# A change to a kernel

A Trainium2 kernel in raw Bass. Each change is traced through the code before it is run; then its result is given, and at the end why.

## The inputs

From the reference program:

~~~python
kernel_name = 'mk_prb_d1_jaxref_r4_476f96'
~~~

The reference program's inputs, by name, type and shape:

~~~text
L0_attn_u: float32 [1, 2048, 512]
L0_attn_in_proj_w: float32 [2320, 512]
L0_attn_conv_w: float32 [1280, 4]
L0_attn_conv_b: float32 [1280]
L0_attn_dt_bias: float32 [16]
L0_attn_A_log: float32 [16]
L0_attn_D_skip: float32 [16]
L0_attn_norm_w: float32 [1024]
L0_attn_out_proj_w: float32 [512, 1024]
L0_ffn_w_gate_router: float32 [8, 512]
L0_ffn_w_gate_proj: float32 [8, 192, 512]
L0_ffn_w_up_proj: float32 [8, 192, 512]
L0_ffn_w_down_proj: float32 [8, 512, 192]
~~~

## The kernel

This version passes the check below. Parts that the changes do not touch are left out, as marked.

~~~python
from contextlib import ExitStack
import concourse.bass as bass
from concourse import mybir
ALU = mybir.AluOpType
ACT = mybir.ActivationFunctionType
AX = mybir.AxisListType
F32 = mybir.dt.float32
F32R = mybir.dt.float32r
BF16 = mybir.dt.bfloat16
U32 = mybir.dt.uint32
I32 = mybir.dt.int32
P = 128
TOKENS, D = 2048, 512
KD = D // P
INNER, STATE, HEADS, HD, TAPS = 1024, 128, 16, 64, 4
XB = INNER // P
CB = XB + 2
E, F = 8, 192
FH = F // 2
T = TOKENS // P
G = T // 2
GT = 2 * P
C = HEADS + E
J = 2 * T + E
# ... lines 25 to 31 left out
class Area:
    def __init__(self, nc, start, end):
        self.nc, self.at, self.end = nc, start, end
    def __call__(self, name, shape, dt=F32):
        size = SIZES[dt]
        for n in shape[1:]:
            size *= n
        at, self.at = self.at, self.at + (size + 31) // 32 * 32
        assert self.at <= self.end, (name, self.at, self.end)
        return self.nc.alloc_sbuf_tensor_at(name, shape, dt, offset=at)
def block(nc, x, w_in, w_dtr, w_out, conv_w, conv_b, dt_bias, a_log, d_skip, norm_w,
          w_gu, w_down, ident_in, tri_in, stri_in, row_in, part_in, out):
    ctx = ExitStack()
    with ctx:
        def sem(name):
            return ctx.enter_context(nc.semaphore(name))
# ... lines 48 to 50 left out
        xth_d = dram("xth_d", (G, P, KD, GT))
        xtl_d = dram("xtl_d", (G, P, KD, GT))
        cs_d = dram("cs_d", (T, HEADS, P))
        y_d = dram("y_d", (J * P, D))
        start = (nc.sbuf_base + 63) // 32 * 32
        top = nc.sbuf_usable_end // 32 * 32
        weights_size = E * (KD * 2 * F + 2 * D) * 2 * 4
        lasting = Area(nc, start, top)
        ident = lasting("ident", [P, P])
        tri = lasting("tri", [P, P])
        cs_tok = lasting("cs_tok", [P, T, HEADS])
        dt_tok = lasting("dt_tok", [P, T, HEADS])
        slot_u = lasting("slot_u", [P, 2, T], U32)
        prob = lasting("prob", [P, 2, T])
# ... lines 65 to 74 left out
        win_stage = Area(nc, lasting.at, top)("win_stage", [P, KD - 1, (CB + XB) * P])
        slice_size = (CB + XB) * P * 4
        stage_in = sem("stage_in")
        front_done = sem("front_done")
        with nc.Block() as engines:
            front_parts = front(nc, Area(nc, lasting.at, top - weights_size), sem, x, w_dtr, dt_bias, a_log,
                                w_gu, w_down, ident_in, tri_in, stri_in, row_in, part_in, xn_d, xth_d, xtl_d, cs_d,
                                ident, tri, cs_tok, dt_tok, slot_u, prob, idx, eidx, guh, gul, dh, dl, odd_stage, front_done)
            expert_parts = experts(nc, Area(nc, lasting.at + PRE * slice_size, top - weights_size), sem, w_in, win_stage, stage_in,
                                   xn_d, y_d, ident, idx, eidx, guh, gul, dh, dl, front_done)
            for name in ("sync", "gpsimd", "scalar", "vector", "tensor"):
                def both(eng, name=name):
                    front_parts[name](eng)
# ... lines 88 to 94 stand in the diff
def by_twos(eng, n, body):
    body(0, 0, 0)
    with eng.Fori(0, (n - 2) // 2) as i:
        body(i * 2 + 1, 1, i)
        body(i * 2 + 2, 0, i + 1)
    body(n - 1, 1, (n - 1) // 2)
def static(i, *values):
    return isinstance(i, int) and i in values
def front(nc, area, sem, x, w_dtr_in, dt_bias, a_log, w_gu, w_down, ident_in, tri_in, stri_in, row_in, part_in,
# ... lines 104 to 106 left out
        sb = area
# ... lines 108 to 110 left out
        part = sb("part", [P, 1])
# ... lines 112 to 125 left out
        over = Area(nc, area.at, area.end)
# ... lines 127 to 136 left out
        sums = [over(f"sums{i}", [P, T, E], BF16) for i in range(2)]
# ... lines 138 to 165 left out
        w_in = [sem(f"ew_in{i}") for i in range(2)]
        w_hi = sem("ew_hi")
        w_lo = sem("ew_lo")
# ... lines 169 to 215 left out
            def body(q, par, r):
                if not static(q, NQ - 1):
                    if not static(q, 0):
                        sp.wait_ge(xn_out, q * 16)
                    sp.dma_start(xin[1 - par][:, :, :], xr[q + 1]).then_inc(x_in[1 - par], 16)
                sp.wait_ge(xn_done, q + 1)
                sp.dma_start(xnr[q], xin[par][:, :, :]).then_inc(xn_out, 16)
                sp.wait_ge(lo_done, q * 2 + 2 + 2)
                sp.dma_start(xth_d[q], xth[par][:, :, :].bitcast(F32)).then_inc(xt_out[par], 16)
                sp.dma_start(xtl_d[q], xtl[par][:, :, :].bitcast(F32)).then_inc(xt_out[par], 16)
# ... lines 226 to 239 left out
            def body(q, par, r):
                pool.wait_ge(mv_done, q + 1)
                pool.tensor_tensor(rstd[:, :], veps[:, :], nhalf[:, :], ALU.pow).then_inc(rstd_done, 1)
                if not static(q, 0, NQ - 1):
                    pool.wait_ge(w_lo, q * 2)
                    pool.dma_start(gur[1 - par][:, :, :], w_gu[q + 1]).then_inc(w_in[1 - par], 16)
                    pool.dma_start(dr[1 - par][:, :, :], w_down[q + 1]).then_inc(w_in[1 - par], 16)
# ... lines 247 to 456 left out
            def body(q, par, r):
                pe.wait_ge(xn_done, q + 1)
                for j in range(2):
                    pe.wait_ge(lo_done, q * 2 + j + 1)
                    for k in range(KD):
                        tr = pe.transpose(pt[j][:, k, :], xin[par][:, j, k * P:(k + 1) * P], ident[:, :])
                    tr.then_inc(tr_done, 1)
                if not static(q, 0):
                    project(q - 1, 1 - par)
# ... lines 466 to 492 left out
def experts(nc, area, sem, w_in, win_stage, stage_in, xn_d, y_d, ident, idx, eidx, guh, gul, dh, dl, front_done):
    with ExitStack() as ctx:
        sb = area
# ... lines 496 to 513 left out
        xg_in = [sem(f"xg_in{i}") for i in range(2)]
        xtr = sem("xtr")
# ... lines 516 to 532 left out
            def body(j, par, r):
                sp.wait_ge(y_done, j + 1 + CR)
                sp.dma_start(y_t[j], yo[par][:, :]).then_inc(y_out[par], 16)
# ... lines 536 to 542 left out
            def body(j, par, r):
                pool.wait_ge(xtr, j + CR - 1) if not static(j, 0) else None
                pool.tensor_copy(ic[par][:, :], idx[:, bass.ds(j, 1)]).then_inc(ic_done, 1)
                pool.wait_ge(ic_done, j + 1)
                pool.sem_inc(ic_ready, 1)
                pool.indirect_dma_start(xg[par][:, :], None, xn_d,
                                        bass.IndirectOffsetOnAxis(ap=ic[par][:, 0:1], axis=0)).then_inc(xg_in[par], 16)
# ... lines 550 to 572 left out
        def vector(dve):
# ... lines 574 to 585 left out
            def body(j, par, r):
# ... lines 587 to 590 left out
                dve.wait_ge(htr, j) if not static(j, 0) else None
# ... lines 592 to 595 left out
                dve.tensor_tensor(hl[par][:, :, :], ph[par][:, :, :], hh[par][:, :, :].bitcast(F32),
                                  ALU.subtract).then_inc(h_lo, 1)
            low(0, 0)
            by_twos(dve, J, body)
        def tensor(pe):
            pe.sem_inc(xtr, CR)
            pe.sem_inc(down, CR)
            pe.wait_ge(front_done, 1)
            def turn(j, par, r):
                pe.wait_ge(xg_in[par], r * 16 + 16)
                pe.wait_ge(x_lo, j - 1 + CR) if not static(j, 0) else None
                for k in range(KD):
                    tr = pe.transpose(px[par][:, k, :], xg[par][:, k * P:(k + 1) * P], ident[:, :])
                tr.then_inc(xtr, 1)
            def of(ww, e, k):
                return ww[:, bass.ds(e, 1), k, :].rearrange("p e n -> p (e n)")
            def gate_up(j, par, e):
# ... lines 613 to 619 left out
                mm.then_inc(gu, 1)
            def down_product(j, par, e):
                pe.wait_ge(h_lo, j + 3)
                pe.wait_ge(y_done, j - 1 + CR) if not static(j, 0) else None
# ... lines 624 to 628 left out
                mm.then_inc(down, 1)
            def turn_hidden(j, par):
                pe.wait_ge(h_done, j + 3)
                pe.wait_ge(h_lo, j + 1)
                for k in range(2):
                    tr = pe.transpose(ph[par][:, k, :], h[:, k * FH:(k + 1) * FH], ident[:, :])
                tr.then_inc(htr, 1)
            def expert_of(j):
                return pe.value_load(eidx[0:1, bass.ds(j, 1)], min_val=0, max_val=E - 1)
            def body(j, par, r):
                gate_up(j, par, expert_of(j))
                if not static(j, J - 1):
                    turn(j + 1, 1 - par, r + par)
                if not static(j, 0):
                    down_product(j - 1, 1 - par, expert_of(j - 1))
                turn_hidden(j, par)
            turn(0, 0, 0)
# ... lines 646 to 663 stand in the diff
        conv_w = sb("conv_w", [P, CB, TAPS])
        conv_b = sb("conv_b", [P, CB])
        d_skip = sb("d_skip", [P, XB])
# ... lines 667 to 692 stand in the diff
        ya = [sb(f"ya{i}", [P, D]) for i in range(2)]
# ... lines 694 to 701 stand in the diff
        pk = pb("pk", [P, 4, P])
        po = pb("po", [P, D])
        w_in_s = [sem(f"w_in_s{k}") for k in range(PRE, KD)]
        w_hi = sem("w_hi")
        w_lo = sem("w_lo")
# ... lines 707 to 714 stand in the diff
        sidx_done = sem("sidx_done")
        sidx_ready = sem("sidx_ready")
        pw_done = sem("pw_done")
        ra_done = sem("ra_done")
        in_full = sem("in_full")
        inx_free = sem("inx_free")
        tz_done = sem("tz_done")
        inz_free = sem("inz_free")
        halo = sem("halo")
        tap = sem("tap")
        ctap = sem("ctap")
        txd = sem("txd")
        xs_done = sem("xs_done")
        btr = sem("btr")
        btok_done = sem("btok_done")
        xtr = sem("xtr_m")
        xdt_done = sem("xdt_done")
        cst_done = sem("cst_done")
        dsub = sem("dsub")
        dec_done = sem("dec_done")
        seg = sem("seg")
        me = sem("me")
        e2_done = sem("e2_done")
        cbt = sem("cbt")
        cbm_done = sem("cbm_done")
        m_done = sem("m_done")
        xdd_done = sem("xdd_done")
        st = sem("st")
        yoff = sem("yoff")
        ydiag = sem("ydiag")
        ye = sem("ye")
        yd = sem("yd")
        cdec = sem("cdec")
        cadd = sem("cadd")
        yadd = sem("yadd")
        ygate = sem("ygate")
        ysqd = sem("ysqd")
# ... lines 752 to 754 left out
        var_done = sem("var_done")
        rstd_done = sem("rstd_done_m")
# ... lines 757 to 788 stand in the diff
                                 cs_d[t][half * XB:(half + 1) * XB, :].unsqueeze(0).broadcast_to([HD, XB, P])
                                 ).then_inc(e2_in, 16)
# ... lines 791 to 818 stand in the diff
        def _(pool):
            for s in (yadd, ygate, xdd_done, cdec, rstd_done):
                pool.sem_inc(s, CR)
# ... lines 822 to 849 stand in the diff
                                     ).then_inc(sidx_done, 1)
                    pool.wait_ge(sidx_done, t + 1)
                    pool.sem_inc(sidx_ready, 1)
# ... lines 853 to 862 stand in the diff
                    pool.tensor_tensor(y[:, :, :], y[:, :, :], e2[:, :, :], ALU.add).then_inc(yadd, 1)
                    pool.wait_ge(yadd, t + 1 + CR)
                    pool.wait_ge(inz_free, g * NZ + NZ + CR)
# ... lines 866 to 940 stand in the diff
            for s in (inx_free, btok_done, dec_done, me, e2_done, ysqd):
                act.sem_inc(s, CR)
# ... lines 943 to 980 stand in the diff
        def _(dve):
            for s in (inz_free, xs_done, xdt_done, cbm_done, m_done, ye, yd, cadd, var_done, o_done, ctap, res_done):
                dve.sem_inc(s, CR)
            dve.sem_inc(o_out, 16)
            dve.memset(ones[:, :], 1.0).then_inc(prep, 1)
            dve.memset(carry[:, :, :, :], 0.0).then_inc(prep, 1)
# ... lines 987 to 1016 stand in the diff
                        dve.tensor_tensor(
                            xdt[:, 4 * half:4 * half + 4, :, :],
                            pxb[half][:, :, :].rearrange("p b (a d) -> p b a d", a=2),
                            dt_tok[:, bass.ds(t, 1), :].rearrange("p t (a b) -> p (t b) a", a=2)
                            [:, 4 * half:4 * half + 4, :].unsqueeze(3).broadcast_to([P, 4, 2, HD]),
# ... lines 1022 to 1072 stand in the diff
                dve.wait_ge(o_out, t * 16 + 16)
# ... lines 1074 to 1088 stand in the diff
                for b in range(XB):
# ... lines 1090 to 1122 stand in the diff
                            cols = carry[:, 4 * half + b, :, :].rearrange("p a d -> p (a d)")
                            mm = pe.matmul(py[0][:, b, :], cols, xs[par][:, XB + 1, tok], start=True, stop=True)
                        mm.then_inc(yoff, 1)
                    def diag(half):
                        pe.wait_ge(yd, t * 2 + half + CR)
# ... lines 1128 to 1151 stand in the diff
    import concourse.bacc as bacc
    from concourse.bass_utils import run_bass_kernel_spmd as run
    a = {k: np.ascontiguousarray(v) for k, v in inputs.items()}
    w = a["L0_attn_in_proj_w"]
    zw, xw, dtw = w[:INNER], w[INNER:INNER + CB * P], w[INNER + CB * P:]
# ... lines 1157 to 1194 left out
~~~

## The check

Each version is built for the chip and then run in the instruction-level simulator with its race detector on. The run must end, and the outputs must be finite and agree with the reference within bounds. A version can fail by a data race, a semaphore race, a deadlock, NaN or inf, wrong values, a read of memory that it has not written, or a refusal by the build. The simulator fills memory that was never written with NaN and refuses most reads of bytes that still belong to an earlier tile.

## Change 1, to the kernel above

~~~diff
--- before.py
+++ after.py
@@ -88,7 +88,7 @@
                     expert_parts[name](eng)
                 {"sync": engines.sync, "gpsimd": engines.gpsimd, "scalar": engines.scalar,
                  "vector": engines.vector, "tensor": engines.tensor}[name](both)
-        mamba(nc, Area(nc, lasting.at + (KD - 1) * slice_size, top), win_stage, stage_in, sem, x, w_in, w_out, conv_w, conv_b, d_skip,
+        mamba(nc, Area(nc, lasting.at + (KD - 1) * slice_size, top), lasting.at, win_stage, stage_in, sem, x, w_in, w_out, conv_w, conv_b, d_skip,
               norm_w, xth_d, xtl_d, cs_d, y_d, ident, tri, cs_tok, dt_tok, slot_u, prob, out)
 PRE = 2
 CR = 1
@@ -646,18 +646,26 @@
             by_twos(pe, J, body)
             down_product(J - 1, 1, expert_of(J - 1))
         return {"sync": sync, "gpsimd": gpsimd, "scalar": scalar, "vector": vector, "tensor": tensor}
-def mamba(nc, area, win_stage, stage_in, sem, x, w_in, w_out_in, conv_w_in, conv_b_in, d_skip_in, norm_w_in,
+def mamba(nc, area, stage_at, win_stage, stage_in, sem, x, w_in, w_out_in, conv_w_in, conv_b_in, d_skip_in, norm_w_in,
           xth_d, xtl_d, cs_d, y_d, ident, tri, cs_tok, dt_tok, slot_u, prob, out):
     NX, NZ = CB // 2, XB // 2
-    NP = NX + NZ
-    PAIRS = ((0, 1, 2, 3, 4), (5, 6, 7, 8))
+    PAIRS = ((True, 0), (True, 1), (True, 2), (False, 0), (True, 3), (True, 4), (False, 1), (False, 2), (False, 3))
+    NP = len(PAIRS)
+    assert NP == NX + NZ
+    TAKEN = ((0, 1, 2, 3), (4, 5, 6, 7, 8))
     with ExitStack() as ctx:
         sb = area
         def pb(name, shape):
             return ctx.enter_context(nc.psum_tensor(name, shape, F32))
-        flat = win_stage[:, :, :].rearrange("p k n -> p (k n)")
-        sizes = (HEADS * P, INNER, INNER, INNER, INNER)
-        starts = [sum(sizes[:n]) for n in range(len(sizes))]
+        wlast = sb("wlast", [P, (CB + XB) * P])
+        wraw = [win_stage[:, k, :] for k in range(KD - 1)] + [wlast[:, :]]
+        over = Area(nc, stage_at, sb.at)
+        m = [over(f"m{i}", [P, HEADS, P]) for i in range(2)]
+        xdt = over("xdt", [P, XB, 2, HD])
+        xdd = over("xdd", [P, XB, 2, HD])
+        y = over("y", [P, XB, P])
+        ysq = over("ysq", [P, XB, P])
+        xl1 = over("xl1", [P, KD, GT], F32R)
         wh = sb("wh", [P, KD, (CB + XB) * P], F32R)
         wl = sb("wl", [P, KD, (CB + XB) * P], F32R)
         wo = sb("wo", [P, XB, D])
@@ -667,26 +675,20 @@
         norm_w = sb("norm_w", [P, XB])
         ones = sb("ones", [P, 1])
         nhalf = sb("nhalf1", [P, 1])
-        xh = sb("xh", [P, KD, GT], F32R)
-        xl = sb("xl", [P, KD, GT], F32R)
+        xh = [sb(f"xh{i}", [P, KD, GT], F32R) for i in range(2)]
+        xl = [sb("xl0", [P, KD, GT], F32R), xl1]
         HALO = TAPS - 1
         raw = sb("raw", [P, CB, HALO + GT])
         xs = [sb(f"xs{i}", [P, CB, GT]) for i in range(2)]
         zs = [sb(f"zs{i}", [P, XB, GT]) for i in range(2)]
         tx = [sb(f"tx{i}", [P, 2, GT]) for i in range(2)]
-        tz = [sb(f"tz{i}", [P, 2, GT]) for i in range(2)]
-        m = flat[:, starts[0]:starts[0] + HEADS * P].rearrange("p (h l) -> p h l", h=HEADS)
         e2 = sb("e2", [P, XB, P])
-        cst = sb("cst", [P, HEADS])
-        dec = sb("dec", [P, HEADS])
-        cd = sb("cd", [P, HEADS])
-        xdt = flat[:, starts[1]:starts[1] + INNER].rearrange("p (b a d) -> p b a d", b=XB, a=2)
-        xdd = flat[:, starts[2]:starts[2] + INNER].rearrange("p (b a d) -> p b a d", b=XB, a=2)
+        cst = [sb(f"cst{i}", [P, HEADS]) for i in range(2)]
+        dec = [sb(f"dec{i}", [P, HEADS]) for i in range(2)]
+        cd = [sb(f"cd{i}", [P, HEADS]) for i in range(2)]
         btok = sb("btok", [P, P])
         cbm = sb("cbm", [P, P])
         carry = sb("carry", [P, XB, 2, HD])
-        y = flat[:, starts[3]:starts[3] + INNER].rearrange("p (b l) -> p b l", b=XB)
-        ysq = flat[:, starts[4]:starts[4] + INNER].rearrange("p (b l) -> p b l", b=XB)
         var = sb("var", [P, 1])
         rstd = sb("rstdy", [P, 1])
         res = sb("res", [P, D])
@@ -694,8 +696,6 @@
         pwt = sb("pwt", [P, 2])
         sidx = sb("sidx", [P, 2], U32)
         o = sb("o", [P, D])
-        wlast = sb("wlast", [P, (CB + XB) * P])
-        wraw = [win_stage[:, k, :] for k in range(KD - 1)] + [wlast[:, :]]
         pi = [pb(f"pi{i}", [P, 2, GT]) for i in range(2)]
         pxb = [pb(f"pxb{i}", [P, 4, P]) for i in range(2)]
         py = [pb(f"py{i}", [P, 4, P]) for i in range(2)]
@@ -707,8 +707,8 @@
         c_in = sem("c_in")
         prep = sem("prep")
         nh_done = sem("nh_done_m")
-        xg_in = sem("xg_in")
-        bc_in = sem("bc_in")
+        xg_in = [sem(f"xt_in{i}") for i in range(2)]
+        bc_in = [sem(f"bc_in{i}") for i in range(2)]
         e2_in = sem("e2_in")
         res_in = sem("res_in")
         ya_in = [sem(f"ya_in{i}") for i in range(2)]
@@ -757,32 +757,24 @@
         res_done = sem("res_done")
         o_done = sem("o_done")
         o_out = sem("o_out")
-        CR = 1
         block = ctx.enter_context(nc.Block())
         out_t = out.rearrange("(t p) d -> t p d", p=P)
         x_t = x.rearrange("(t p) d -> t p d", p=P)
         def groups(eng, body):
-            body(0, 0)
-            with eng.Fori(0, (G - 2) // 2) as i:
-                body(i * 2 + 1, 1)
-                body(i * 2 + 2, 0)
-            body(G - 1, 1)
-        def is_last(g):
-            return isinstance(g, int) and g == G - 1
+            by_twos(eng, G, lambda g, par, r: body(g, par))
         @block.sync
         def _(sp):
             for k in range(PRE, KD):
                 sp.dma_start(wraw[k], w_in[:, k, :]).then_inc(w_in_s[k - PRE], 16)
-            sp.dma_start(wo[:, :, :], w_out_in).then_inc(c_in, 16)
             sp.dma_start(conv_w[:, :, :], conv_w_in).then_inc(c_in, 16)
             sp.dma_start(conv_b[:, :], conv_b_in).then_inc(c_in, 16)
             sp.dma_start(d_skip[:, :], d_skip_in).then_inc(c_in, 16)
             sp.dma_start(norm_w[:, :], norm_w_in).then_inc(c_in, 16)
-            def load_x(g):
-                sp.dma_start(xh[:, :, :].bitcast(F32), xth_d[g]).then_inc(xg_in, 16)
-                sp.dma_start(xl[:, :, :].bitcast(F32), xtl_d[g]).then_inc(xg_in, 16)
-            def load_decays(t):
-                sp.dma_start(m[:, :, :], cs_d[t].unsqueeze(0).broadcast_to([P, HEADS, P])).then_inc(bc_in, 16)
+            def load_x(g, par):
+                sp.dma_start(xh[par][:, :, :].bitcast(F32), xth_d[g]).then_inc(xg_in[par], 16)
+                sp.dma_start(xl[par][:, :, :].bitcast(F32), xtl_d[g]).then_inc(xg_in[par], 16)
+            def load_decays(t, c):
+                sp.dma_start(m[c][:, :, :], cs_d[t].unsqueeze(0).broadcast_to([P, HEADS, P])).then_inc(bc_in[c], 16)
             def load_decays2(t):
                 for half in range(2):
                     sp.dma_start(e2[half * HD:(half + 1) * HD, :, :],
@@ -791,28 +783,32 @@
             def store(t):
                 sp.wait_ge(o_done, t + 1 + CR)
                 sp.dma_start(out_t[t], o[:, :]).then_inc(o_out, 16)
-            load_x(0)
-            load_decays2(0)
-            sp.wait_ge(w_lo, KD - 1)
-            load_decays(0)
-            sp.wait_ge(in_full, NP + CR)
-            load_x(1)
+            load_x(0, 0)
+            sp.dma_start(wo[:, :, :], w_out_in).then_inc(c_in, 16)
+            sp.wait_ge(w_lo, KD)
+            load_decays(0, 0)
+            load_x(1, 1)
             def body(g, par):
                 for c in range(2):
                     t = g * 2 + c
-                    if c == 0 and not (isinstance(g, int) and g in (0, G - 1)):
+                    if not static(t, T - 1):
+                        sp.wait_ge(ydiag, t * 2 + CR)
+                        load_decays(t + 1, 1 - c)
+                    if c == 0 and not static(g, G - 2, G - 1):
                         sp.wait_ge(in_full, g * NP + NP + CR)
-                        load_x(g + 1)
-                    if not (isinstance(t, int) and t == 0):
+                        load_x(g + 2, par)
+                    sp.wait_ge(yadd, t + CR)
+                    load_decays2(t)
+                    if not static(t, 0):
                         store(t - 1)
                     sp.dma_start(res[:, :], x_t[t]).then_inc(res_in, 16)
-                    if is_last(g) and c == 1:
-                        continue
-                    sp.wait_ge(ydiag, t * 2 + 2 + CR)
-                    load_decays(t + 1)
-                    sp.wait_ge(yadd, t + 1 + CR)
-                    load_decays2(t + 1)
-            groups(sp, body)
+            body(0, 0)
+            body(1, 1)
+            with sp.Fori(0, (G - 4) // 2) as i:
+                body(i * 2 + 2, 0)
+                body(i * 2 + 3, 1)
+            body(G - 2, 0)
+            body(G - 1, 1)
             store(T - 1)
             sp.wait_ge(o_out, 16 * T + 16)
         @block.gpsimd
@@ -822,28 +818,29 @@
             pool.sem_inc(tree, 3)
             pool.memset(nhalf[:, :], -0.5).then_inc(nh_done, 1)
             pool.wait_ge(nh_done, 1)
-            def out_parts(t):
+            def sums(t):
                 pool.wait_ge(ysqd, t + 1 + CR)
                 pool.tensor_tensor(ysq[:, 0:4, :], ysq[:, 0:4, :], ysq[:, 4:8, :], ALU.add).then_inc(tree, 1)
                 pool.wait_ge(tree, t * 3 + 4)
                 pool.tensor_tensor(ysq[:, 0:2, :], ysq[:, 0:2, :], ysq[:, 2:4, :], ALU.add).then_inc(tree, 1)
                 pool.wait_ge(tree, t * 3 + 5)
                 pool.tensor_tensor(ysq[:, 0:1, :], ysq[:, 0:1, :], ysq[:, 1:2, :], ALU.add).then_inc(tree, 1)
+            def factor(t):
                 pool.wait_ge(var_done, t + 1 + CR)
                 pool.wait_ge(o_done, t + CR)
                 pool.tensor_tensor(rstd[:, :], var[:, :], nhalf[:, :], ALU.pow).then_inc(rstd_done, 1)
             def body(g, par):
                 for c in range(2):
                     t = g * 2 + c
-                    first = isinstance(t, int) and t == 0
+                    first = static(t, 0)
                     pool.wait_ge(xdt_done, t * 2 + 2 + CR)
                     pool.wait_ge(dec_done, t + 1 + CR)
                     pool.wait_ge(st, t + CR)
                     pool.tensor_tensor(xdd[:, :, :, :], xdt[:, :, :, :],
-                                       dec[:, :].rearrange("p (a b) -> p b a", a=2).unsqueeze(3)
+                                       dec[c][:, :].rearrange("p (a b) -> p b a", a=2).unsqueeze(3)
                                        .broadcast_to([P, XB, 2, HD]), ALU.mult).then_inc(xdd_done, 1)
                     if not first:
-                        out_parts(t - 1)
+                        sums(t - 1)
                     if not first:
                         pool.wait_ge(res_done, t + CR)
                     pool.tensor_copy(sidx[:, :], slot_u[:, :, bass.ds(t, 1)].rearrange("p k t -> p (k t)")
@@ -853,10 +850,12 @@
                     for n in range(2):
                         pool.indirect_dma_start(ya[n][:, :], None, y_d, bass.IndirectOffsetOnAxis(ap=sidx[:, n:n + 1], axis=0)
                                                 ).then_inc(ya_in[n], 16)
+                    if not first:
+                        factor(t - 1)
                     pool.wait_ge(yoff, t * 2 + 2 + CR)
                     pool.wait_ge(cadd, t * 2 + CR)
                     pool.tensor_tensor(carry[:, :, :, :], carry[:, :, :, :],
-                                       cd[:, :].rearrange("p (a b) -> p b a", a=2).unsqueeze(3)
+                                       cd[c][:, :].rearrange("p (a b) -> p b a", a=2).unsqueeze(3)
                                        .broadcast_to([P, XB, 2, HD]), ALU.mult).then_inc(cdec, 1)
                     pool.wait_ge(yd, t * 2 + 2 + CR)
                     pool.wait_ge(ye, t * 2 + 2 + CR)
@@ -866,75 +865,69 @@
                     pool.tensor_tensor(y[:, :, :], y[:, :, :], zs[par][:, :, c * P:(c + 1) * P],
                                        ALU.mult).then_inc(ygate, 1)
             groups(pool, body)
-            out_parts(T - 1)
-        def stage_x_act(act, g, i, par):
-            act.wait_ge(in_full, g * NP + i + 1 + CR)
-            if i == 0:
-                act.wait_ge(ctap, g * (3 * CB) + CR)
-                act.copy(raw[:, :, 0:HALO], raw[:, :, GT:GT + HALO]).then_inc(halo, 1)
-                act.wait_ge(halo, g + 1)
-            act.copy(raw[:, 2 * i:2 * i + 2, HALO:HALO + GT], pi[i % 2][:, :, :]).then_inc(inx_free, 1)
-            act.wait_ge(inx_free, g * NX + i + 1 + CR)
-            for b in (2 * i, 2 * i + 1):
-                act.activation(xs[par][:, b, :], raw[:, b, 0:GT], ACT.Identity, bias=conv_b[:, b:b + 1],
-                               scale=conv_w[:, b, 0:1]).then_inc(tap, 1)
-        def tanh_x_act(act, g, i, par):
-            act.wait_ge(ctap, g * (3 * CB) + 6 * i + 6 + CR)
-            act.wait_ge(xs_done, g * NX + i - 1 + CR) if i >= 2 or not (isinstance(g, int) and g == 0) else None
-            act.activation(tx[i % 2][:, :, :], xs[par][:, 2 * i:2 * i + 2, :], ACT.Tanh).then_inc(txd, 1)
-        def stage_z_act(act, g, i):
-            act.wait_ge(in_full, g * NP + i + 1 + CR)
-            j = i - NX
-            act.wait_ge(inz_free, g * NZ + j - 1 + CR) if j >= 2 or not (isinstance(g, int) and g == 0) else None
-            act.activation(tz[j % 2][:, :, :], pi[i % 2][:, :, :], ACT.Tanh, scale=0.5).then_inc(tz_done, 1)
-        def stage_act(act, g, i, par):
-            if i < NX:
-                stage_x_act(act, g, i, par)
+            sums(T - 1)
+            factor(T - 1)
+        def stage_act(act, g, n, par):
+            convolved, i = PAIRS[n]
+            act.wait_ge(in_full, g * NP + n + 1 + CR)
+            if convolved:
+                if i == 0:
+                    act.wait_ge(ctap, g * (3 * CB) + CR)
+                    act.copy(raw[:, :, 0:HALO], raw[:, :, GT:GT + HALO]).then_inc(halo, 1)
+                    act.wait_ge(halo, g + 1)
+                act.copy(raw[:, 2 * i:2 * i + 2, HALO:HALO + GT], pi[n % 2][:, :, :]).then_inc(inx_free, 1)
+                act.wait_ge(inx_free, g * NX + i + 1 + CR)
+                for b in (2 * i, 2 * i + 1):
+                    act.activation(xs[par][:, b, :], raw[:, b, 0:GT], ACT.Identity, bias=conv_b[:, b:b + 1],
+                                   scale=conv_w[:, b, 0:1]).then_inc(tap, 1)
             else:
-                stage_z_act(act, g, i)
-            if 1 <= i <= NX:
-                tanh_x_act(act, g, i - 1, par)
-        def stage_dve(dve, g, i, par):
-            if i < NX:
+                act.activation(zs[par][:, 2 * i:2 * i + 2, :], pi[n % 2][:, :, :], ACT.Tanh, scale=0.5
+                               ).then_inc(tz_done, 1)
+            convolved, i = PAIRS[n - 1]
+            if n and convolved:
+                act.wait_ge(ctap, g * (3 * CB) + 6 * i + 6 + CR)
+                if i >= 2 or not static(g, 0):
+                    act.wait_ge(xs_done, g * NX + i - 1 + CR)
+                act.activation(tx[i % 2][:, :, :], xs[par][:, 2 * i:2 * i + 2, :], ACT.Tanh).then_inc(txd, 1)
+        def stage_dve(dve, g, n, par):
+            convolved, i = PAIRS[n]
+            if convolved:
                 for k in range(1, TAPS):
                     for b in (2 * i, 2 * i + 1):
-                        n = 6 * i + 2 * (k - 1) + (b - 2 * i)
                         if k == 1:
                             dve.wait_ge(tap, g * CB + b + 1)
                         else:
-                            dve.wait_ge(ctap, g * (3 * CB) + n - 1 + CR)
+                            dve.wait_ge(ctap, g * (3 * CB) + 6 * i + 2 * (k - 1) + (b - 2 * i) - 1 + CR)
                         dve.scalar_tensor_tensor(out=xs[par][:, b, :], in0=raw[:, b, k:k + GT],
                                                  scalar=conv_w[:, b, k:k + 1], in1=xs[par][:, b, :],
                                                  op0=ALU.mult, op1=ALU.add).then_inc(ctap, 1)
             else:
-                j = i - NX
-                dve.wait_ge(tz_done, g * NZ + j + 1)
-                dve.scalar_tensor_tensor(out=zs[par][:, 2 * j:2 * j + 2, :], in0=tz[j % 2][:, :, :], scalar=1.0,
-                                         in1=pi[i % 2][:, :, :], op0=ALU.add, op1=ALU.mult).then_inc(inz_free, 1)
-            if 1 <= i <= NX:
-                j = i - 1
-                dve.wait_ge(txd, g * NX + j + 1)
-                dve.scalar_tensor_tensor(out=xs[par][:, 2 * j:2 * j + 2, :], in0=tx[j % 2][:, :, :], scalar=1.0,
-                                         in1=xs[par][:, 2 * j:2 * j + 2, :], op0=ALU.add,
+                dve.wait_ge(tz_done, g * NZ + i + 1)
+                zz = zs[par][:, 2 * i:2 * i + 2, :]
+                dve.scalar_tensor_tensor(out=zz, in0=zz, scalar=1.0, in1=pi[n % 2][:, :, :],
+                                         op0=ALU.add, op1=ALU.mult).then_inc(inz_free, 1)
+            convolved, i = PAIRS[n - 1]
+            if n and convolved:
+                dve.wait_ge(txd, g * NX + i + 1)
+                xx = xs[par][:, 2 * i:2 * i + 2, :]
+                dve.scalar_tensor_tensor(out=xx, in0=tx[i % 2][:, :, :], scalar=1.0, in1=xx, op0=ALU.add,
                                          op1=ALU.mult).then_inc(xs_done, 1)
-        def stage_pe(pe, g, i):
-            first = isinstance(g, int) and g == 0
-            if i == 0:
-                pe.wait_ge(xg_in, g * 32 + 32)
-            if i < 2:
-                if not first:
-                    pe.wait_ge(inz_free, g * NZ - (i == 1) + CR)
-            elif i - 2 < NX:
-                pe.wait_ge(inx_free, g * NX + i - 1 + CR)
-            else:
-                pe.wait_ge(inz_free, g * NZ + i - 2 - NX + 1 + CR)
+        def stage_pe(pe, g, n, par, r):
+            convolved, i = PAIRS[n]
+            if n == 0:
+                pe.wait_ge(xg_in[par], r * 32 + 32)
+            if n >= 2:
+                conv2, i2 = PAIRS[n - 2]
+                pe.wait_ge(inx_free, g * NX + i2 + 1 + CR) if conv2 else pe.wait_ge(inz_free, g * NZ + i2 + 1 + CR)
+            elif not static(g, 0):
+                pe.wait_ge(inz_free, g * NZ - n + CR)
             for h in range(2):
-                n = 0
-                cols = slice((2 * i + h) * P, (2 * i + h + 1) * P)
-                for ww, xx in ((wh, xh), (wl, xh), (wh, xl)):
+                at = (2 * i + h + (0 if convolved else CB)) * P
+                k3 = 0
+                for ww, xx in ((wh, xh[par]), (wl, xh[par]), (wh, xl[par])):
                     for k in range(KD):
-                        mm = pe.matmul(pi[i % 2][:, h, :], ww[:, k, cols], xx[:, k, :], start=n == 0, stop=n == 11)
-                        n += 1
+                        mm = pe.matmul(pi[n % 2][:, h, :], ww[:, k, at:at + P], xx[:, k, :], start=k3 == 0, stop=k3 == 11)
+                        k3 += 1
             mm.then_inc(in_full, 1)
         @block.scalar
         def _(act):
@@ -943,38 +936,55 @@
             for k in range(KD):
                 act.wait_ge(stage_in, 16 * PRE) if k < PRE else act.wait_ge(w_in_s[k - PRE], 16)
                 act.copy(wh[:, k, :], wraw[k]).then_inc(w_hi, 1)
-            act.wait_ge(prep, 5)
-            for i in range(NP):
-                stage_act(act, 0, i, 0)
+            act.wait_ge(prep, 4)
+            def decay_factors(t, c):
+                act.wait_ge(dsub, t + 1)
+                if not static(t, 0):
+                    act.wait_ge(cdec, t - 1 + CR)
+                act.activation(dec[c][:, :], dec[c][:, :], ACT.Exp)
+                act.activation(cd[c][:, :], m[c][:, :, P - 1], ACT.Exp).then_inc(dec_done, 1)
+                act.wait_ge(dec_done, t + 1 + CR)
+            def kernel_part(t, c, part, parts):
+                for h in range(HEADS * part // parts, HEADS * (part + 1) // parts):
+                    act.activation(m[c][:, h, :], m[c][:, h, :], ACT.Relu, bias=cst[c][:, h:h + 1],
+                                   scale=-1.0).then_inc(seg, 1)
+                if part == parts - 1:
+                    act.wait_ge(seg, t * HEADS + HEADS)
+                    act.activation(m[c][:, :, :], m[c][:, :, :], ACT.Exp, scale=-1.0).then_inc(me, 1)
             def square(t):
                 act.wait_ge(ygate, t + 1 + CR)
                 act.wait_ge(ss, t + CR)
                 act.activation(ysq[:, :, :], y[:, :, :], ACT.Square).then_inc(ysqd, 1)
+            for n in range(NP):
+                stage_act(act, 0, n, 0)
+                if n == 3:
+                    decay_factors(0, 0)
+                if n > 3:
+                    kernel_part(0, 0, n - 4, NP - 4)
             def body(g, par):
                 for c in range(2):
                     t = g * 2 + c
-                    first = isinstance(t, int) and t == 0
+                    taken = TAKEN[c] if not static(g, G - 1) else ()
+                    more = not static(t, T - 1)
                     act.wait_ge(btr, t + 1)
                     act.wait_ge(st, t + CR)
                     act.copy(btok[:, :], pk[:, 0, :]).then_inc(btok_done, 1)
-                    act.wait_ge(dsub, t + 1)
-                    act.wait_ge(xdd_done, t + CR)
-                    act.activation(dec[:, :], dec[:, :], ACT.Exp)
-                    act.wait_ge(cdec, t + CR)
-                    act.activation(cd[:, :], m[:, :, P - 1], ACT.Exp).then_inc(dec_done, 1)
+                    for n in taken[:1]:
+                        stage_act(act, g + 1, n, 1 - par)
                     act.wait_ge(e2_in, t * 32 + 32)
                     act.activation(e2[:, :, :], e2[:, :, :], ACT.Exp).then_inc(e2_done, 1)
-                    if not first:
+                    if more:
+                        decay_factors(t + 1, 1 - c)
+                        kernel_part(t + 1, 1 - c, 0, 4)
+                    if not static(t, 0):
                         square(t - 1)
-                    act.wait_ge(dec_done, t + 1 + CR)
-                    for h in range(HEADS):
-                        act.activation(m[:, h, :], m[:, h, :], ACT.Relu, bias=cst[:, h:h + 1],
-                                       scale=-1.0).then_inc(seg, 1)
-                    act.wait_ge(seg, t * HEADS + HEADS)
-                    act.activation(m[:, :, :], m[:, :, :], ACT.Exp, scale=-1.0).then_inc(me, 1)
-                    if not is_last(g):
-                        for i in PAIRS[c]:
-                            stage_act(act, g + 1, i, 1 - par)
+                    for part in range(1, 4):
+                        for n in taken[part:part + 1]:
+                            stage_act(act, g + 1, n, 1 - par)
+                        if more:
+                            kernel_part(t + 1, 1 - c, part, 4)
+                    for n in taken[4:]:
+                        stage_act(act, g + 1, n, 1 - par)
             groups(act, body)
             square(T - 1)
         @block.vector
@@ -987,30 +997,47 @@
             for k in range(KD):
                 dve.wait_ge(w_hi, k + 1)
                 dve.tensor_tensor(wl[:, k, :], wraw[k], wh[:, k, :].bitcast(F32), ALU.subtract).then_inc(w_lo, 1)
-            dve.memset(raw[:, :, :], 0.0).then_inc(prep, 1)
+            dve.memset(raw[:, :, GT:GT + HALO], 0.0).then_inc(prep, 1)
             dve.wait_ge(c_in, 80)
-            dve.tensor_scalar(conv_w[:, :, :], conv_w[:, :, :], 0.5, None, ALU.mult).then_inc(prep, 1)
+            dve.tensor_scalar(conv_w[:, :, :], conv_w[:, :, :], 0.5, None, ALU.mult)
             dve.tensor_scalar(conv_b[:, :], conv_b[:, :], 0.5, None, ALU.mult).then_inc(prep, 1)
+            def decay_differences(t, g, c):
+                dve.wait_ge(bc_in[c], g * 16 + 16)
+                if not static(t, 0):
+                    dve.wait_ge(me, t - 1 + CR)
+                    dve.wait_ge(xdd_done, t - 1 + CR)
+                dve.tensor_copy(cst[c][:, :], cs_tok[:, bass.ds(t, 1), :].rearrange("p t h -> p (t h)")
+                                ).then_inc(cst_done, 1)
+                dve.wait_ge(cst_done, t + 1)
+                dve.tensor_tensor(dec[c][:, :], m[c][:, :, P - 1], cst[c][:, :], ALU.subtract).then_inc(dsub, 1)
+            for n in range(NP):
+                stage_dve(dve, 0, n, 0)
+                if n == 1:
+                    decay_differences(0, 0, 0)
             for b in range(XB):
                 ins = dve.tensor_scalar(wo[:, b, :], wo[:, b, :], norm_w[:, b:b + 1], 0.5, ALU.mult, ALU.mult)
             ins.then_inc(prep, 1)
-            for i in range(NP):
-                stage_dve(dve, 0, i, 0)
             def body(g, par):
                 for c in range(2):
                     t = g * 2 + c
                     tok = slice(c * P, (c + 1) * P)
-                    first = isinstance(t, int) and t == 0
-                    dve.wait_ge(bc_in, t * 16 + 16)
-                    dve.wait_ge(me, t + CR)
-                    dve.wait_ge(res_done, t + CR)
-                    dve.tensor_copy(pwt[:, :], prob[:, :, bass.ds(t, 1)].rearrange("p k t -> p (k t)")
-                                    ).then_inc(pw_done, 1)
-                    dve.tensor_copy(cst[:, :], cs_tok[:, bass.ds(t, 1), :].rearrange("p t h -> p (t h)")
-                                    ).then_inc(cst_done, 1)
-                    dve.wait_ge(cst_done, t + 1)
-                    dve.wait_ge(xdd_done, t + CR)
-                    dve.tensor_tensor(dec[:, :], m[:, :, P - 1], cst[:, :], ALU.subtract).then_inc(dsub, 1)
+                    first = static(t, 0)
+                    taken = TAKEN[c] if not static(g, G - 1) else ()
+                    def decayed(half):
+                        blocks = slice(4 * half, 4 * half + 4)
+                        dve.wait_ge(yoff, t * 2 + half + 1 + CR)
+                        dve.wait_ge(e2_done, t + 1 + CR)
+                        dve.tensor_tensor(e2[:, blocks, :], py[0][:, :, :], e2[:, blocks, :], ALU.mult).then_inc(ye, 1)
+                    def own(half):
+                        dve.wait_ge(ydiag, t * 2 + half + 1 + CR)
+                        if half == 0:
+                            dve.wait_ge(op, t + CR)
+                            dve.wait_ge(ysqd, t + CR)
+                        for b in range(4 * half, 4 * half + 4):
+                            ins = dve.scalar_tensor_tensor(
+                                out=y[:, b, :], in0=xs[par][:, b, tok], scalar=d_skip[:, b:b + 1],
+                                in1=py[1][:, b - 4 * half, :], op0=ALU.mult, op1=ALU.add)
+                        ins.then_inc(yd, 1)
                     dve.wait_ge(ydiag, t * 2 + CR)
                     for half in range(2):
                         dve.wait_ge(xtr, t * 2 + half + 1)
@@ -1022,51 +1049,50 @@
                             ALU.mult).then_inc(xdt_done, 1)
                     dve.wait_ge(cbt, t + 1)
                     dve.tensor_tensor(cbm[:, :], pk[:, 1, :], tri[:, :], ALU.mult).then_inc(cbm_done, 1)
-                    pairs = PAIRS[c] if not is_last(g) else ()
-                    for i in pairs[:2]:
-                        stage_dve(dve, g + 1, i, 1 - par)
                     dve.wait_ge(me, t + 1 + CR)
                     dve.wait_ge(cbm_done, t + 1 + CR)
-                    dve.tensor_tensor(m[:, :, :], m[:, :, :],
+                    dve.tensor_tensor(m[c][:, :, :], m[c][:, :, :],
                                       cbm[:, :].unsqueeze(1).broadcast_to([P, HEADS, P]), ALU.mult).then_inc(m_done, 1)
+                    if not static(t, T - 1):
+                        decay_differences(t + 1, g + c, 1 - c)
+                    for n in taken[:2]:
+                        stage_dve(dve, g + 1, n, 1 - par)
+                    if not first:
+                        variance(t - 1)
+                    decayed(0)
                     if not first:
                         finish(t - 1)
-                    dve.wait_ge(e2_done, t + 1 + CR)
-                    dve.wait_ge(pw_done, t + 1)
-                    dve.wait_ge(res_in, t * 16 + 16)
-                    dve.wait_ge(ya_in[0], t * 16 + 16)
-                    dve.scalar_tensor_tensor(out=res[:, :], in0=ya[0][:, :], scalar=pwt[:, 0:1], in1=res[:, :],
-                                             op0=ALU.mult, op1=ALU.add).then_inc(ra_done, 1)
-                    for half in range(2):
-                        blocks = slice(4 * half, 4 * half + 4)
-                        dve.wait_ge(yoff, t * 2 + half + 1 + CR)
-                        dve.tensor_tensor(e2[:, blocks, :], py[0][:, :, :], e2[:, blocks, :], ALU.mult).then_inc(ye, 1)
-                        dve.wait_ge(ydiag, t * 2 + half + 1 + CR)
-                        dve.wait_ge(op, t + CR)
-                        dve.wait_ge(ysqd, t + CR)
-                        for b in range(4 * half, 4 * half + 4):
-                            ins = dve.scalar_tensor_tensor(
-                                out=y[:, b, :], in0=xs[par][:, b, tok], scalar=d_skip[:, b:b + 1],
-                                in1=py[1][:, b - 4 * half, :], op0=ALU.mult, op1=ALU.add)
-                        ins.then_inc(yd, 1)
-                        if half == 0:
-                            for i in pairs[2:3]:
-                                stage_dve(dve, g + 1, i, 1 - par)
-                    dve.wait_ge(ra_done, t + 1)
-                    dve.wait_ge(ya_in[1], t * 16 + 16)
-                    dve.scalar_tensor_tensor(out=res[:, :], in0=ya[1][:, :], scalar=pwt[:, 1:2], in1=res[:, :],
-                                             op0=ALU.mult, op1=ALU.add).then_inc(res_done, 1)
+                    decayed(1)
+                    own(0)
+                    for n in taken[2:3]:
+                        stage_dve(dve, g + 1, n, 1 - par)
+                    own(1)
                     dve.wait_ge(cdec, t + 1 + CR)
                     for half in range(2):
                         dve.wait_ge(st, t + 1 + CR)
                         sl = carry[:, 4 * half:4 * half + 4, :, :].rearrange("p b a d -> p (b a d)")
                         dve.tensor_tensor(sl, pxb[half][:, :, :].rearrange("p b l -> p (b l)"), sl,
                                           ALU.add).then_inc(cadd, 1)
-                    for i in pairs[3:]:
-                        stage_dve(dve, g + 1, i, 1 - par)
-            def finish(t):
+                    for n in taken[3:4]:
+                        stage_dve(dve, g + 1, n, 1 - par)
+                    dve.wait_ge(res_done, t + CR)
+                    dve.tensor_copy(pwt[:, :], prob[:, :, bass.ds(t, 1)].rearrange("p k t -> p (k t)")
+                                    ).then_inc(pw_done, 1)
+                    dve.wait_ge(pw_done, t + 1)
+                    dve.wait_ge(res_in, t * 16 + 16)
+                    dve.wait_ge(ya_in[0], t * 16 + 16)
+                    dve.scalar_tensor_tensor(out=res[:, :], in0=ya[0][:, :], scalar=pwt[:, 0:1], in1=res[:, :],
+                                             op0=ALU.mult, op1=ALU.add).then_inc(ra_done, 1)
+                    dve.wait_ge(ra_done, t + 1)
+                    dve.wait_ge(ya_in[1], t * 16 + 16)
+                    dve.scalar_tensor_tensor(out=res[:, :], in0=ya[1][:, :], scalar=pwt[:, 1:2], in1=res[:, :],
+                                             op0=ALU.mult, op1=ALU.add).then_inc(res_done, 1)
+                    for n in taken[4:]:
+                        stage_dve(dve, g + 1, n, 1 - par)
+            def variance(t):
                 dve.wait_ge(ss, t + 1 + CR)
                 dve.tensor_scalar(var[:, :], pk[:, 2, 0:1], 0.25 / INNER, EPS, ALU.mult, ALU.add).then_inc(var_done, 1)
+            def finish(t):
                 dve.wait_ge(rstd_done, t + 1 + CR)
                 dve.wait_ge(op, t + 1 + CR)
                 dve.wait_ge(res_done, t + 1 + CR)
@@ -1074,15 +1100,16 @@
                 dve.scalar_tensor_tensor(out=o[:, :], in0=po[:, :], scalar=rstd[:, 0:1], in1=res[:, :],
                                          op0=ALU.mult, op1=ALU.add).then_inc(o_done, 1)
             groups(dve, body)
+            variance(T - 1)
             finish(T - 1)
         @block.tensor
         def _(pe):
             for s in (in_full, st, yoff, ydiag, op, ss):
                 pe.sem_inc(s, CR)
             pe.wait_ge(w_lo, KD)
-            for i in range(NP):
-                stage_pe(pe, 0, i)
-            pe.wait_ge(prep, 6)
+            for n in range(NP):
+                stage_pe(pe, 0, n, 0, 0)
+            pe.wait_ge(prep, 5)
             def project(t):
                 pe.wait_ge(ygate, t + 1 + CR)
                 pe.wait_ge(o_done, t + CR)
@@ -1090,33 +1117,17 @@
                     mm = pe.matmul(po[:, :], y[:, b, :], wo[:, b, :], start=b == 0, stop=b == XB - 1)
                 mm.then_inc(op, 1)
                 pe.wait_ge(tree, t * 3 + 6)
-                pe.wait_ge(cbm_done, t + 2 + CR) if not (isinstance(t, int) and t == T - 1) else None
+                if not static(t, T - 1):
+                    pe.wait_ge(cbm_done, t + 2 + CR)
                 pe.matmul(pk[:, 2, 0:1], ysq[:, 0, :], ones[:, :], start=True, stop=True).then_inc(ss, 1)
-            def body(g, par):
+            def body(g, par, r):
                 for c in range(2):
                     t = g * 2 + c
                     tok = slice(c * P, (c + 1) * P)
-                    first = isinstance(t, int) and t == 0
-                    pairs = PAIRS[c] if not is_last(g) else ()
-                    pe.wait_ge(xs_done, g * NX + NX + CR)
-                    pe.wait_ge(var_done, t - 1 + CR) if not first and not (isinstance(t, int) and t == 1) else None
-                    pe.transpose(pk[:, 0, :], xs[par][:, XB, tok], ident[:, :]).then_inc(btr, 1)
-                    pe.wait_ge(cadd, t * 2 + CR)
-                    for half in range(2):
-                        for b in range(4):
-                            tr = pe.transpose(pxb[half][:, b, :], xs[par][:, 4 * half + b, tok], ident[:, :])
-                        tr.then_inc(xtr, 1)
-                    for i in pairs[:1]:
-                        stage_pe(pe, g + 1, i)
-                    pe.wait_ge(btok_done, t + 1 + CR)
-                    pe.matmul(pk[:, 1, :], xs[par][:, XB, tok], xs[par][:, XB + 1, tok], start=True,
-                              stop=True).then_inc(cbt, 1)
-                    for i in pairs[1:2]:
-                        stage_pe(pe, g + 1, i)
-                    if not first:
-                        project(t - 1)
-                    for i in pairs[2:3]:
-                        stage_pe(pe, g + 1, i)
+                    taken = TAKEN[c] if not static(g, G - 1) else ()
+                    def stage(n):
+                        for k in taken[n:n + 1]:
+                            stage_pe(pe, g + 1, k, 1 - par, r + par)
                     def off(half):
                         pe.wait_ge(ye, t * 2 + half + CR)
                         for b in range(4):
@@ -1128,24 +1139,40 @@
                         for b in range(4):
                             for a in range(2):
                                 mm = pe.matmul(py[1][a * HD:(a + 1) * HD, b, :], xdt[:, 4 * half + b, a, :],
-                                               m[:, a * XB + 4 * half + b, :], start=True, stop=True)
+                                               m[c][:, a * XB + 4 * half + b, :], start=True, stop=True)
                         mm.then_inc(ydiag, 1)
+                    pe.wait_ge(xs_done, g * NX + NX + CR)
+                    if not static(t, 0, 1):
+                        pe.wait_ge(var_done, t - 1 + CR)
+                    pe.wait_ge(cbm_done, t + CR)
+                    pe.transpose(pk[:, 0, :], xs[par][:, XB, tok], ident[:, :]).then_inc(btr, 1)
+                    pe.wait_ge(cadd, t * 2 + CR)
+                    for half in range(2):
+                        for b in range(4):
+                            tr = pe.transpose(pxb[half][:, b, :], xs[par][:, 4 * half + b, tok], ident[:, :])
+                        tr.then_inc(xtr, 1)
+                    pe.wait_ge(btok_done, t + 1 + CR)
+                    pe.matmul(pk[:, 1, :], xs[par][:, XB, tok], xs[par][:, XB + 1, tok], start=True,
+                              stop=True).then_inc(cbt, 1)
+                    stage(0)
+                    stage(1)
+                    if not static(t, 0):
+                        project(t - 1)
                     off(0)
+                    stage(2)
+                    off(1)
+                    pe.wait_ge(m_done, t + 1 + CR)
+                    diag(0)
                     pe.wait_ge(xdd_done, t + 1 + CR)
                     for half in range(2):
                         mm = pe.matmul(pxb[half][:, :, :].rearrange("p b l -> p (b l)"), btok[:, :],
                                        xdd[:, 4 * half:4 * half + 4, :, :].rearrange("p b a d -> p (b a d)"),
                                        start=True, stop=True)
                     mm.then_inc(st, 1)
-                    pe.wait_ge(m_done, t + 1 + CR)
-                    diag(0)
-                    for i in pairs[3:4]:
-                        stage_pe(pe, g + 1, i)
-                    off(1)
                     diag(1)
-                    for i in pairs[4:]:
-                        stage_pe(pe, g + 1, i)
-            groups(pe, body)
+                    stage(3)
+                    stage(4)
+            by_twos(pe, G, body)
             project(T - 1)
 def kernel(**inputs):
     import numpy as np
~~~

### Trace

1. Hunks in order.
- The `mamba` call gains `lasting.at`.
- `PAIRS` interleaves convolved and gate pairs; `TAKEN` gives chunk 0 n=0..3 and chunk 1 n=4..8.
- `wlast` moves first in the area; `m0`, `m1`, `xdt`, `xdd`, `y`, `ysq`, `xl1` overlay the staging bytes.
- `xh`, `xl`, `cst`, `dec`, `cd`, `xg_in`, `bc_in` are doubled; `tz` is gone and the tanh lands in `zs`.
- `sync` prefetches x two groups ahead and decays one chunk ahead.
- `gpsimd` splits `out_parts` into `sums` and `factor`.
- `scalar` computes the next chunk's decay kernel in parts.
- `vector` and `tensor` are reordered; `prep` thresholds fall by one.

2. Space of the overlay. One slice is 18*128*4 = 9216 bytes, and four are 36864. The overlay takes 2*8192 + 4*4096 + 4096 = 36864. This fits exactly, and every size is a multiple of 32.

3. Main area in bytes: wlast 9216, wh and wl 73728, wo 16384, small constants 352, xh 8192, xl0 4096, raw 10368, xs 20480, zs 16384, tx 4096, e2 4096, cst/dec/cd 384, btok and cbm 1024, carry 4096, var and rstd 64, res 2048, ya 4096, pwt and sidx 64, o 2048. The sum is 181216, or 208864 with the three slices below it. The old set was 192 bytes smaller (tz 4096 gone, one xh 4096 added, three small pairs added). The printed lasting tensors add 3328 (idx and eidx perhaps 320), giving about 212512 against about 208 KiB. The base and lines 65 to 74 are not shown, so a small risk remains.

4. Are staging bytes overwritten while still read? `m[0]` and `xl[1]` are loaded after `sp.wait_ge(w_lo, KD)`. `w_lo` comes from the vector read of `wraw[k]`, itself after `w_hi` from the scalar read. Both readers are finished. `m[1]` follows on the same queue. `xdt` needs `xtr` from a tensor engine that waited `w_lo`; `xdd`, `y` and `ysq` follow from it.

5. `prep`: ones 1, carry 2, raw halo 3, conv_b 4, wo 5. The scalar engine waits 4 and the tensor engine 5. `conv_w` lost its increment, but the conv_b instruction follows it on VectorE, which the Trainium skill calls strict FIFO (VectorE page's neighbour, "TensorE: Matmul & The Clock Gate"). Only columns 256..258 of `raw` are cleared; the scalar engine copies them to 0..2 and fills 3..258, so every column read is written.

6. x buffers. Prologue loads groups 0 and 1. The sync body g loads g+2 into `par` after `in_full >= 9g+10`, that is, all nine products of group g. G = 8: bodies 0, 1, loop 2..5, then 6 and 7, which load nothing. The tensor wait uses `r + par`: from g=0 it is 0 (32), from g=1 it is 1 (64), from g=6, r=3, it is 3 (128). Each is correct, and no second load shares a semaphore with an unmet wait.

7. `pi` banks. n=2 waits for conv 0, n=5 for the gate pair 0 (n=3), n=8 for gate pair 1 (n=6). At the next group n=0 asks `inz_free >= 4g+1` (n=8 freed) and n=1 one less (n=7 freed). For gate pairs the scalar read precedes the vector read through `tz_done`. Weight columns start at CB*P for gates, the old position.

8. Does the tanh into `zs[1-par]` overrun the pool's read at t = 2g-1? The first gate pair is n=3, emitted at part 3, after `square(t - 1)` waited `ygate >= t+1`. That wait closes it. For `xs[1-par]`, n=0 comes earlier, before the square: it needs `in_full`, whose product follows `cadd >= 2t+1` on the tensor engine; `cadd` of t-1 follows the vector engine's `own(1)`, and the tensor engine's own reads precede. Ordered.

9. Doubled decays. `load_decays(t+1, 1-c)` waits `ydiag >= 2t+1`, so both diagonals of t-1 are done, and these follow the vector multiply and all scalar work on that buffer. `bc_in`: t+1 with c=0 waits g*16+16 on buffer 1; with c=1, (g+1)*16+16 on buffer 0. Both match the load counts. `cst[c]` is rewritten after `me >= t` (chunk t-2 finished), `dec[c]` after `xdd_done >= t`, `cd[c]` after `cdec >= t`. The scalar engine starts ReLU in place only after `dec_done >= t+2` for its own chunk, so the last column is read first.

10. `xdt` lost a direct `xdd_done` wait. In body t-1 the vector engine waited `st >= t+1`, and that product waited `xdd_done` for t-1. The pool's read is finished. `ydiag >= 2t+1` covers the tensor reads.

11. Bank `pk`. The transpose of t waits `cbm_done >= t+1` and `var_done >= t`, and btok of t-1 was waited. The score product waits `btok_done`. The `ss` product waits cbm of chunk t. The variance read of t-1 is followed by no `pk` write until body t+1, which asks `var_done >= t+1`, exactly that variance. No conflict.

12. Deadlock, middle trip t. Vector: xdt, cbm, m, differences for t+1, two stages, variance(t-1). The latter needs `project(t-1)`, hence `tree`, hence `square(t-1)`; the scalar engine reaches it after `decay_factors(t+1)`, whose `dsub` is already out. Stage n=1 or 5 on scalar follows the square, which needs only `ygate` t-1 and `ss` t-2. Then `decayed(0)` frees off(1); `finish(t-1)` needs `factor(t-1)`, which the pool reaches with `res_done` of t-1 met. `own(0)` frees diag(1), with `st` before it needing only early `xdd`. Stages 2, 3 and 4 occur after their producers on all three engines. No cycle.

13. Sync at t: e2(t) is loaded before `store(t-1)`, while the vector engine needs `e2_done` before `finish(t-1)`. Placing the load first avoids that cycle. `res` is loaded after the store, thus after `finish(t-1)` read it.

14. Ends. Prologue: `dsub` is issued after vector stage 1 and awaited after scalar stage 3; kernel parts 0..4 of 5 cover 16 heads. At t = T-1 there is no decay work for a next chunk; variance, sums, factor, square and project of T-1 all run. `pk` is safe there because `m_done` implied cbm.

15. Convolution counts. taps run b = 0..9 across i in order, so `g*CB+b+1` holds. At n=4 the preceding pair is a gate, so no tanh; pair 3 closes at n=5, pair 4 at n=6. For n=0, `PAIRS[-1]` is guarded by `n and`.

16. Names. `xh0`, `xl0` and `xt_in0` could collide with names in lines left out; this cannot be settled.

17. Weighing: no ordering or value fault emerges. The riskiest new access is the scalar tanh into `zs[1-par]`, closed by `act.wait_ge(ygate, t + 1 + CR)` in `square`. Remaining risk is space or a name in unseen lines. The forecast is a pass.

Verdict before the run: it passes the check (chance of passing: 80 in 100).

### Result

The version passed the check.

## Why change 1 passed

A near version failed with a semaphore race:

~~~text
SemaphoreRace: DVE (I-3002) waits for semaphore $170 bc_in >= 16, which can be met by SP (I-1706) (incremented it to 16) and also by SP (I-1710) (incremented it to 32): on hardware the wait may pass after either.
~~~

From that version to this one (the hunks that bear on the fault; 3 others are left out):

~~~diff
--- before.py
+++ after.py
@@ -709,5 +709,5 @@
         nh_done = sem("nh_done_m")
         xg_in = [sem(f"xt_in{i}") for i in range(2)]
-        bc_in = sem("bc_in")
+        bc_in = [sem(f"bc_in{i}") for i in range(2)]
         e2_in = sem("e2_in")
         res_in = sem("res_in")
@@ -775,5 +775,5 @@
                 sp.dma_start(xl[par][:, :, :].bitcast(F32), xtl_d[g]).then_inc(xg_in[par], 16)
             def load_decays(t, c):
-                sp.dma_start(m[c][:, :, :], cs_d[t].unsqueeze(0).broadcast_to([P, HEADS, P])).then_inc(bc_in, 16)
+                sp.dma_start(m[c][:, :, :], cs_d[t].unsqueeze(0).broadcast_to([P, HEADS, P])).then_inc(bc_in[c], 16)
             def load_decays2(t):
                 for half in range(2):
@@ -1002,6 +1002,6 @@
             dve.tensor_scalar(conv_w[:, :, :], conv_w[:, :, :], 0.5, None, ALU.mult)
             dve.tensor_scalar(conv_b[:, :], conv_b[:, :], 0.5, None, ALU.mult).then_inc(prep, 1)
-            def decay_differences(t, c):
-                dve.wait_ge(bc_in, t * 16 + 16)
+            def decay_differences(t, g, c):
+                dve.wait_ge(bc_in[c], g * 16 + 16)
                 if not static(t, 0):
                     dve.wait_ge(me, t - 1 + CR)
@@ -1014,5 +1014,5 @@
                 stage_dve(dve, 0, n, 0)
                 if n == 1:
-                    decay_differences(0, 0)
+                    decay_differences(0, 0, 0)
             for b in range(XB):
                 ins = dve.tensor_scalar(wo[:, b, :], wo[:, b, :], norm_w[:, b:b + 1], 0.5, ALU.mult, ALU.mult)
@@ -1055,5 +1055,5 @@
                                       cbm[:, :].unsqueeze(1).broadcast_to([P, HEADS, P]), ALU.mult).then_inc(m_done, 1)
                     if not static(t, T - 1):
-                        decay_differences(t + 1, 1 - c)
+                        decay_differences(t + 1, g + c, 1 - c)
                     for n in taken[:2]:
                         stage_dve(dve, g + 1, n, 1 - par)
~~~

The easiest place to break was the decay prefetch. In sync body 0 the wait before `load_decays(t + 1, 1 - c)` is `ydiag >= 1`, which the credit already meets, so the loads of chunks 0 and 1 can be in flight together.

In the near version both raised one `bc_in`. The message says the vector engine's wait for 16 could be met by SP (I-1706), to 16, or SP (I-1710), to 32. Those are likely the loads of chunks 0 and 1.

The deciding rule is in the message, and the Trainium skill's DMA page agrees: two DMAs in flight that share a semaphore can pass a wait before the earlier one has landed.

Here `.then_inc(bc_in[c], 16)` and `dve.wait_ge(bc_in[c], g * 16 + 16)` give each buffer its own count. On `bc_in[0]` the next load, chunk 2, is issued at t = 1 after `ydiag >= 3`. Both diagonals of chunk 0 are then done, and they follow the vector engine's wait for 16. At most one load per semaphore is unconsumed.

The earlier kernel could share `bc_in` because its next load waited `ydiag, t * 2 + 2 + CR`, the current chunk's diagonals.

On a chip. No chip run of this version is shown, and a pass in the simulator leaves that open.

The trace in hindsight. The forecast was right. Step 9 decided it: it counted the loads per `bc_in` buffer and found the `ydiag >= 2t+1` gate. It did not ask what one shared semaphore would have allowed, nor say that chunk 0's wait precedes the second load on its buffer.



Step 5 leaned on queue order for `conv_w`, whose own increment was removed; the cited page gives FIFO order. The pass settles the checker's view only.

The space doubt of step 3 (about 212512 bytes of about 208 KiB, with lines left out) and the name doubt of step 16 rested on unprinted lines; the build settles both.

To carry over. When a DMA prefetch is moved one turn earlier into a doubled buffer, check whether two loads can be in flight on one semaphore. If they can, give each buffer its own semaphore, and order its next load after the consumer's wait for the previous one or after the previous load's increments.
